# A change to a kernel

A Trainium2 kernel in raw Bass. Each change is traced through the code before it is run; then its result is given, and at the end why.

## The inputs

The reference program's inputs, by name, type and shape:

~~~text
x: float32 [8, 128, 512]
itok_B_9_3973: int32 [8]
condB_codebook: float32 [8]
L0_cond_conv_w: float32 [1, 1, 5]
L0_ffn_w_gate: float32 [1376, 512]
L0_ffn_w_up: float32 [1376, 512]
L0_ffn_w_down: float32 [512, 1376]
L1_cond_weight: float32 [512, 512]
L1_cond_scale_log: float32 [512, 4, 1]
L1_cond_lora_A: float32 [64, 512]
L1_cond_lora_B: float32 [512, 64]
L1_ffn_W_base: float32 [512, 512]
L1_ffn_b_base: float32 [512]
L1_ffn_lora_A: float32 [16, 8, 512]
L1_ffn_lora_B: float32 [16, 512, 8]
L1_ffn_router_W: float32 [16, 512]
L1_ffn_router_b: float32 [16]
L1_ffn_domain_prior: float32 [16]
L1_ffn_active: int32 [4]
~~~

## The kernel

This version passes the check below. Parts that the changes do not touch are left out, as marked.

~~~python
from contextlib import ExitStack
import concourse.bass as bass
from concourse import mybir
F32 = mybir.dt.float32
F32R = mybir.dt.float32r
BF16 = mybir.dt.bfloat16
I16 = mybir.dt.int16
I32 = mybir.dt.int32
ALU = mybir.AluOpType
ACT = mybir.ActivationFunctionType
AX = mybir.AxisListType
P = 128
NB, E, H = 8, 128, 512
F = 1376
KH = H // P
KF = -(-F // P)
FL = F - (KF - 1) * P
CHUNKS = [(0, 464), (464, 464), (928, 448)]
NC = len(CHUNKS)
NCB = 8
NT = NCB - 1
GROUP = 128
RANK0 = 64
LORA0_FACTOR = 32.0 / RANK0
NE, NACT, RK = 16, 4, 8
ZC = NACT * RK
ZL = ZC + NACT
ZS = 3 * ZC + 2
TAPS = 5
SMALL = NCB + TAPS + NB + NACT
NW = float(F * H)
QMAX = 127.0
EPS = 1e-5
ROUND = 1.5 * 2 ** 23
WARM_UP = 3
ROW_BLOCKS = (0, 2, 1, 3)
DOWN_PARTS = [(0, 3, P), (3, 3, P), (6, 2, P), (8, 2, P), (KF - 1, 1, FL)]
DOWN_BY_ACT = (0, 2, 3, 4)
def build(nc, x, small, w_gate_t, w_up_t, w_down_t, cond_w, scale_log, lora0, w_base_t, b_base,
          lora1, router, out):
    with ExitStack() as ctx:
        def sb(name, shape, dt=F32):
            return ctx.enter_context(nc.sbuf_tensor(name, shape, dt))
        def sem(name):
            return ctx.enter_context(nc.semaphore(name))
        bank = [ctx.enter_context(nc.psum_tensor(f"bank{i}", [P, 512], F32)) for i in range(8)]
        bank_hT = [bank[0][:].bitcast(BF16), bank[1][:].bitcast(BF16)]
        bank_down = bank[2]
        bank_xT = bank[3][:].bitcast(BF16)
        bank_zt = [bank[3], bank[1]]
        bank_zr = bank[3]
        bank_zs = [bank[3], bank[1]]
        bank_m = [bank[7], bank[6], bank[0], bank[1]]
        bank_ms = bank[2]
        bank_delta = bank[0:4]
        bank_cb = bank[4:8]
        bank_sel = bank[0]
        bank_b = bank[1]
        bank_conv = bank[2][:, 0:NB]
        bank_total = [bank[3][:, 0:KH], bank[5][:, 0:KH], bank[1][:, 0:len(DOWN_PARTS)]]
        bank_warm = bank[4]
        bank_g = [bank[4], bank[6]]
        bank_u = [bank[5], bank[7]]
        bank_y = [bank[i] for i in (4, 5, 6, 7, 2, 0, 4, 5)]
        xs = sb("xs", [P, NB, H])
        raw = [sb("raw_gate_down", [P, KF * H]), sb("raw_up", [P, KH * F])]
        raw_gate = raw[0][:, 0:KH * F].rearrange("p (k f) -> p k f", k=KH)
        raw_up = raw[1][:, :].rearrange("p (k f) -> p k f", k=KH)
        raw_down = raw[0][:, :].rearrange("p (j h) -> p j h", j=KF)
        cond = sb("cond", [P, KH, H])
        wbt = sb("wbt", [P, KH, H])
        lora_sb = sb("lora_sb", [P, 2, H])
        lora_a, lora_bt = lora_sb[0:RANK0, 0, :], lora_sb[0:RANK0, 1, :]
        slog = sb("slog", [P, KH, KH])
        small_sb = sb("small_sb", [P, SMALL])
        cb = small_sb[:, 0:NCB]
        cw = small_sb[:, NCB:NCB + TAPS]
        len_i = small_sb[:, NCB + TAPS:NCB + TAPS + NB].bitcast(I32)
        act_i = small_sb[:, NCB + TAPS + NB:SMALL].bitcast(I32)
        l1ab = sb("l1ab", [NE * RK, 2, H])
        l1a, l1b = l1ab[:, 0, :], l1ab[:, 1, :]
        rwp = sb("rwp", [NE, H + 2])
        rw, pr = rwp[:, 0:H], rwp[:, H:H + 2]
        bb = sb("bb", [1, H])
        t_iota = sb("t_iota", [P, H])
        diff = sb("diff", [P, P])
        pick = sb("pick", [P, NACT, RK])
        part = sb("part", [P, 1])
        ident = sb("ident", [P, P])
        ident_b = sb("ident_b", [P, P], BF16)
        fold_two = sb("fold_two", [P, ZL])
        fold_tmp = sb("fold_tmp", [P, ZL])
        ones = sb("ones", [P, P])
        bias_rows = sb("bias_rows", [1, ZS])
        low_row = sb("low_row", [P, 1])
        sign_row = sb("sign_row", [P, 1])
        tmp_row = sb("tmp_row", [P, 1])
        two_row = sb("two_row", [P, 1])
        cbm = sb("cbm", [P, 4])
        cbn = sb("cbn", [P, NCB])
        th = sb("th", [P, NT])
        step = sb("step", [P, NT])
        step_h = sb("step_h", [P, NT], F32R)
        step_l = sb("step_l", [P, NT])
        diag_h = sb("diag_h", [P, NB, P], F32R)
        diag_l = sb("diag_l", [P, NT, P], F32R)
        scl = sb("scl", [P, KH, KH])
        scl_inv = sb("scl_inv", [P, KH, KH])
        delta = sb("delta", [P, KH, H])
        fr = sb("fr", [P, 4, KH * H], F32R)
        mask = [fr[:, i, :].rearrange("p (k h) -> p k h", k=KH) for i in range(4)]
        x1t_h = fr[:, 0:2, :].rearrange("p a (b k e) -> p (a b) k e", b=4, k=KH)
        x1t_l = fr[:, 2:4, :].rearrange("p a (b k e) -> p (a b) k e", b=4, k=KH)
        table_use = sb("table_use", [P, 1])
        junk = sb("junk", [P, H])
        act_f = sb("act_f", [P, NACT])
        act_n = sb("act_n", [P, NACT])
        act8 = sb("act8", [P, NACT])
        sel_er = sb("sel_er", [P, ZS])
        sel_e = sb("sel_e", [NE, NACT])
# ... lines 121 to 124 left out
        b_high = fr[0:ZS, 3, 3 * H:4 * H]
        b_stack = sb("b_stack", [ZS, H], F32R)
        len_f = sb("len_f", [P, NB])
        len_r = sb("len_r", [P, NB])
# ... lines 129 to 138 left out
        s_u = sb("s_u", [P, NB])
        wsum = sb("wsum", [P, 3, len(DOWN_PARTS)])
        wtot = sb("wtot", [P, 3])
        wscale = sb("wscale", [P, 3])
# ... lines 143 to 182 left out
        zz_h = diag_l[:].rearrange("p t c -> p (t c)")[:, 0:NB * ZC].rearrange("p (b c) -> p b c", b=NB)
        zt = diag_h[0:ZS, :, :]
        ld_small, ld_lora, ld_slog, ld_exp = sem("ld_small"), sem("ld_lora"), sem("ld_slog"), sem("ld_exp")
        ld_cond = [sem(f"ld_cond{k}") for k in range(KH)]
# ... lines 187 to 189 left out
        ld_up = [sem(f"ld_up{k}") for k in range(KH)]
        ld_down = [sem(f"ld_down{i}") for i in range(len(DOWN_PARTS))]
        stored = sem("stored")
        iota_done = sem("iota_done")
        ident_done = sem("ident_done")
# ... lines 195 to 209 left out
        b_done = sem("b_done")
# ... lines 211 to 239 left out
        msh_done = sem("msh_done")
        msl_done = sem("msl_done")
        m_out = sem("m_out")
        mh_done = sem("mh_done")
        ml_done = sem("ml_done")
        xq_done = sem("xq_done")
        xt_ps = sem("xt_ps")
        xt_done = sem("xt_done")
        gu_ps = sem("gu_ps")
        silu_done = sem("silu_done")
        hmul_done = sem("hmul_done")
        hscale_done = sem("hscale_done")
        hint_done = sem("hint_done")
        hb_done = sem("hb_done")
        ht_ps = sem("ht_ps")
        ht_done = sem("ht_done")
        down_ps = sem("down_ps")
        x1_done = sem("x1_done")
        x1t_ps = sem("x1t_ps")
        x1h_done = sem("x1h_done")
        x1l_done = sem("x1l_done")
        zlt_ps = sem("zlt_ps")
        zlt_done = sem("zlt_done")
        zl_ps = sem("zl_ps")
        lmax_done = sem("lmax_done")
        ex_done = sem("ex_done")
        zs_done = sem("zs_done")
        zt_ps = sem("zt_ps")
        zt_done = sem("zt_done")
        y_ps = sem("y_ps")
        res_done = sem("res_done")
        dve_chain = sem("dve_chain")
        def chunk_no(b, c):
            return NC * b + c
        block = ctx.enter_context(nc.Block())
        @block.sync
        def _(sp):
            cond_v = cond_w.rearrange("(k p) h -> p k h", p=P)
            for k in range(KH):
                sp.dma_start(cond[:, k, :], cond_v[:, k, :]).then_inc(ld_cond[k], 16)
            sp.dma_start(l1ab[:], lora1).then_inc(ld_exp, 16)
            sp.dma_start(rwp[:], router).then_inc(ld_exp, 16)
            sp.dma_start(bb[:], b_base).then_inc(ld_exp, 16)
            sp.dma_start(wbt[:], w_base_t.rearrange("(k p) c -> p k c", p=P)).then_inc(ld_wbase, 16)
            for b in range(NB):
                sp.dma_start(xs[:, b, :], x[b]).then_inc(ld_x[b], 16)
            gate_v = w_gate_t.rearrange("(k p) f -> p k f", p=P)
            up_v = w_up_t.rearrange("(k p) f -> p k f", p=P)
            for k in range(KH):
                sp.dma_start(raw_gate[:, k, :], gate_v[:, k, :]).then_inc(ld_gate[k], 16)
            for k in range(KH):
                sp.dma_start(raw_up[:, k, :], up_v[:, k, :]).then_inc(ld_up[k], 16)
            sp.wait_ge(tern_out, NC)
            for i, (j0, n, rows) in enumerate(DOWN_PARTS):
                src = w_down_t[j0 * P:j0 * P + (n - 1) * P + rows, :].rearrange("(j p) h -> p j h", p=rows)
                sp.dma_start(raw_down[0:rows, j0:j0 + n, :], src).then_inc(ld_down[i], 16)
            for b in range(NB):
                sp.wait_ge(res_done, b + 1)
                sp.dma_start(out[b], xs[:, b, :]).then_inc(stored, 16)
            sp.wait_ge(stored, 16 * NB)
        @block.gpsimd
        def _(pool):
            pool.iota(diff[:], [[-1, P]], 0, 1, allow_small_or_imprecise_dtypes=True).then_inc(iota_done, 1)
            pool.iota(pick[:], [[0, NACT], [-1, RK]], 0, 1, allow_small_or_imprecise_dtypes=True).then_inc(iota_done, 1)
            pool.iota(part[:], [[0, 1]], 0, 1, allow_small_or_imprecise_dtypes=True).then_inc(iota_done, 1)
            pool.memset(sel_er[:], 0.0).then_inc(iota_done, 1)
            pool.iota(t_iota[:], [[1, H]], 0, 0, allow_small_or_imprecise_dtypes=True).then_inc(iota_done, 1)
            pool.memset(ones[:], 1.0).then_inc(iota_done, 1)
            pool.memset(bias_rows[:], 1.0).then_inc(iota_done, 1)
            pool.wait_ge(iota_done, 7)
            pool.memset(bias_rows[:, 0:3 * ZC], 0.0).then_inc(iota_done, 2)
            pool.tensor_scalar(low_row[:], part[:], float(2 * ZC), None, ALU.is_ge).then_inc(rows_done, 1)
            pool.tensor_scalar(tmp_row[:], part[:], float(3 * ZC), None, ALU.is_equal).then_inc(rows_done, 1)
            pool.wait_ge(rows_done, 2)
            pool.tensor_tensor(low_row[:], low_row[:], tmp_row[:], ALU.subtract).then_inc(rows_done, 1)
            pool.wait_ge(rows_done, 3)
            pool.tensor_scalar(sign_row[:], low_row[:], -2.0, 1.0, ALU.mult, ALU.add).then_inc(rows_done, 1)
            pool.tensor_scalar(two_row[:], part[:], float(3 * ZC), 1.0, ALU.is_lt, ALU.add).then_inc(rows_done, 1)
            pool.tensor_scalar(fold_two[:], diff[:, 0:ZL], 0.0, None, ALU.is_equal).then_inc(rows_done, 1)
            pool.tensor_scalar(fold_tmp[:], diff[:, 0:ZL], float(ZL), None, ALU.is_equal).then_inc(rows_done, 1)
            pool.wait_ge(rows_done, 7)
            pool.tensor_tensor(fold_two[:], fold_two[:], fold_tmp[:], ALU.add).then_inc(rows_done, 1)
            for k in range(0, KH, 2):
                pool.wait_ge(norm_step, k + 1)
                v = cond[:, k, :].rearrange("p (g i) -> p g i", g=KH)
                pool.tensor_tensor(v, v, scl_inv[:, k, :].unsqueeze(2).broadcast_to([P, KH, GROUP]),
                                   ALU.mult).then_inc(norm_done, 1)
            pool.wait_ge(ld_small, 16)
            pool.tensor_scalar(band[:], diff[:], -2.0, cw[:, 0:1], ALU.is_equal, ALU.mult).then_inc(band_step, 1)
            for i in range(1, TAPS):
                pool.tensor_scalar(band_t[:], diff[:], float(i - 2), cw[:, i:i + 1], ALU.is_equal,
                                   ALU.mult).then_inc(band_step, 1)
                pool.wait_ge(band_step, 2 * i)
                pool.tensor_tensor(band[:], band[:], band_t[:], ALU.add)\
                    .then_inc(band_step if i < TAPS - 1 else band_done, 1)
                if i < TAPS - 1:
                    pool.wait_ge(band_step, 2 * i + 1)
            pool.wait_ge(ch_done, 1)
            pool.tensor_tensor(m_l[:], wbt[:], m_h[:].bitcast(F32), ALU.subtract)\
                .then_inc(cl_done, 1)
            pool.wait_ge(delta_done, KH)
            for k in range(0, KH, 2):
                pool.wait_ge(value_done, k + 1)
                pool.tensor_tensor(cond[:, k, :], cond[:, k, :], delta[:, k, :], ALU.add).then_inc(weff_even, 1)
            for k in range(0, KH, 2):
                pool.wait_ge(wh_done, ROW_BLOCKS.index(k) + 1)
                pool.tensor_tensor(w_l[:, k, :], cond[:, k, :], w_h[:, k, :].bitcast(F32),
                                   ALU.subtract).then_inc(wl_even, 1)
            pool.wait_ge(xq_done, 1)
            for b in range(1, NB):
                pool.wait_ge(qx_done, 1 + b // 2)
                if b >= 2:
                    pool.wait_ge(xq_done, b)
                pool.tensor_scalar(junk[:], xs[:, b, :], gate[:, b:b + 1], qx[:, b:b + 1],
                                   ALU.mult, ALU.mult).then_inc(xf_done, 1)
                pool.wait_ge(xf_done, b)
                if b >= 2:
                    pool.wait_ge(xt_ps, b - 1)
                pool.tensor_scalar(xq_b[:, b % 2, :], junk[:], ROUND, ROUND, ALU.add,
                                   ALU.subtract).then_inc(xq_done, 1)
            for k in range(KH):
# ... lines 361 to 364 left out
        def _(act):
# ... lines 366 to 372 left out
            def diagonals(i):
                act.activation(diag_h[:, i, :], ident[:], ACT.Copy,
                               scale=step_h[:, i:i + 1].bitcast(F32)).then_inc(diag_done, 1)
                act.activation(diag_l[:, i, :], ident[:], ACT.Copy, scale=step_l[:, i:i + 1]).then_inc(diag_done, 1)
# ... lines 377 to 389 left out
            def weight_sum(i, k, src, rows=P):
                n = src.shape[1] * (src.shape[2] if len(src.shape) > 2 else 1)
                dst = junk_a[0:rows, 0:n]
                if k > 0:
                    act.wait_ge(wsum_done[i], k)
                elif i > 0:
                    act.wait_ge(wsum_done[i - 1], KH)
                if len(src.shape) > 2:
                    dst = dst.rearrange("p (j h) -> p j h", j=src.shape[1])
                act.activation(dst, src, ACT.Abs, accum_out=wsum[0:rows, i, k:k + 1]).then_inc(wsum_done[i], 1)
# ... lines 400 to 403 left out
            def weight_sum_up(k):
                act.wait_ge(ld_up[k], 16)
                weight_sum(1, k, raw_up[:, k, :])
            def rounded_chunk(i, c):
                n = i * NC + c
                f0, w = CHUNKS[c]
                act.wait_ge(winv_done, i + 1)
                if n >= 2:
                    act.wait_ge(tern_out, n - 1)
                src = (raw_gate, raw_up)[i]
                act.activation(tern_i[:, n % 2, 0:KH * w].rearrange("p (k f) -> p k f", k=KH),
                               src[:, :, f0:f0 + w], ACT.Copy, scale=winv[:, i:i + 1]).then_inc(tern_int, 1)
            weight_sum_up(0)
            for n, k in enumerate(ROW_BLOCKS):
                act.wait_ge(*((weff_even, k // 2 + 1) if k % 2 == 0 else (weff_odd, k // 2 + 1)))
                act.activation(w_h[:, k, :], cond[:, k, :], ACT.Copy).then_inc(wh_done, 1)
# ... lines 420 to 433 left out
            def x_evacuate(b):
                act.wait_ge(xt_ps, b + 1)
                if b >= 2:
                    act.wait_ge(gu_ps, NC * (b - 1))
                act.activation(xq_t[:, b % 2, :, :], bank_xT[:, 0:H].rearrange("p (k e) -> p k e", k=KH),
                               ACT.Copy).then_inc(xt_done, 1)
# ... lines 440 to 446 left out
            def weight_sum_down(i):
                j0, n, rows = DOWN_PARTS[i]
                act.wait_ge(ld_down[i], 16)
                weight_sum(2, i, raw_down[0:rows, j0:j0 + n, :], rows)
            def rounded_down(i):
                j0, n, rows = DOWN_PARTS[i]
                act.wait_ge(winv_done, 3)
                act.wait_ge(tern_out, 2 * NC + max(i - 1, 0))
                act.activation(tern_i[0:rows, i % 2, 0:n * H].rearrange("p (k f) -> p k f", k=n),
                               raw_down[0:rows, j0:j0 + n, :], ACT.Copy,
                               scale=winv[0:rows, 2:3]).then_inc(tern_int, 1)
            def silu_chunk(b, c):
                n = chunk_no(b, c)
                w = CHUNKS[c][1]
                act.wait_ge(gu_ps, n + 1)
                if n >= 2:
                    act.wait_ge(hmul_done, n - 1)
                act.activation(silu[:, n % 2, 0:w], bank_g[n % 2][:, 0:w], ACT.Silu,
                               scale=s_g[:, b:b + 1]).then_inc(silu_done, 1)
            def hidden_round(b):
                act.wait_ge(hscale_done, b + 1)
                if b >= 2:
                    act.wait_ge(hb_done, b - 1)
                act.activation(h_i[:, b % 2, :], hbuf[b % 2], ACT.Copy,
                               scale=hq[:, b:b + 1]).then_inc(hint_done, 1)
            def hidden_evacuate(b):
                for half, (j0, j1) in enumerate(((0, 6), (6, KF - 1))):
                    act.wait_ge(ht_ps, 2 * b + half + 1)
                    if b >= 2 and half == 0:
                        act.wait_ge(down_ps, b - 1)
                    src = bank_hT[half]
                    if half == 1:
                        act.activation(h_t[0:FL, b % 2, KF - 1, :], src[0:FL, (j1 - j0) * P:(j1 - j0 + 1) * P],
                                       ACT.Copy).then_inc(ht_done, 1)
                    act.activation(h_t[:, b % 2, j0:j1, :],
                                   src[:, 0:(j1 - j0) * P].rearrange("p (j e) -> p j e", e=P),
                                   ACT.Copy).then_inc(ht_done, 1)
            def m_high(k):
                act.wait_ge(m_out, k + 1)
                act.activation(m_h[:, k, :], m_full[:, k, :], ACT.Copy).then_inc(mh_done, 1)
            def x1_high(b):
                act.wait_ge(x1t_ps, b + 1)
                act.activation(x1t_h[:, b, :, :], bank_down[:].rearrange("p (k e) -> p k e", k=KH),
                               ACT.Copy).then_inc(x1h_done, 1)
# ... lines 491 to 533 left out
            for i in range(2):
                act.wait_ge(zt_ps, i + 1)
                act.activation(zt[:, 4 * i:4 * i + 4, :], bank_zs[i][0:ZS, :].rearrange("p (b e) -> p b e", b=4),
                               ACT.Copy).then_inc(zt_done, 1)
        @block.tensor
        def _(pe):
            def keep_clock(n):
                for i in range(n):
                    pe.matmul(bank_warm[:], ident[:], t_iota[:], start=True, stop=True)
            pe.wait_ge(ident_done, 2)
            pe.wait_ge(iota_done, 6)
            keep_clock(WARM_UP)
            pe.wait_ge(lora_scaled, 1)
            for k in range(KH):
                pe.matmul(bank_delta[k][:], lora_bt[:, k * P:(k + 1) * P], lora_a,
                          start=True, stop=True).then_inc(delta_ps, 1)
            keep_clock(WARM_UP)
            def weight_total(i, dst, parts):
                pe.wait_ge(wsum_done[i], parts)
                pe.matmul(dst, ones[:], wsum[:, i, 0:parts], start=True, stop=True).then_inc(wtot_ps, 1)
            def selection(k):
                if k == 0:
                    pe.wait_ge(sel_done, 2)
                    pe.wait_ge(ld_exp, 48)
                if k < KH:
                    pe.matmul(bank_sel[:, k * ZL:k * ZL + ZC], l1a[:, k * P:(k + 1) * P], sel_er[:, 0:ZC],
                              start=True, stop=True)
                    pe.matmul(bank_sel[:, k * ZL + ZC:(k + 1) * ZL], rw[:, k * P:(k + 1) * P], sel_e[:],
                              start=True, stop=True)
                else:
                    for i in range(2):
                        mm = pe.matmul(bank_sel[:, KH * ZL + i * NACT:KH * ZL + (i + 1) * NACT], pr_bc[:, i, :],
                                       sel_e[:], start=True, stop=True)
                    mm.then_inc(sel_ps, 1)
            pe.wait_ge(delta_done, KH)
            def codebook(t, k):
                pe.matmul(bank_cb[k][:], diag_h[:, t, :], mask[t % 4][:, k, :], start=(t == 0), stop=False)
                return pe.matmul(bank_cb[k][:], diag_l[:, t, :], mask[t % 4][:, k, :], start=False,
                                 stop=(t == NT - 1))
            for t in range(4):
# ... lines 574 to 589 left out
            pe.wait_ge(delta_done, 2)
            pe.matmul(bank_b[0:ZS, :], sel_er[:], l1b, start=True, stop=False)
            pe.matmul(bank_b[0:ZS, :], bias_rows[:], bb[:], start=False, stop=True).then_inc(b_ps, 1)
            def x_transposes(b):
                pe.wait_ge(xq_done, b + 1)
                pe.wait_ge(ident_done, 2)
                if b == 0:
                    pe.wait_ge(wtot_read, 1)
                else:
                    pe.wait_ge(xt_done, b)
                for k in range(KH):
                    mm = pe.transpose(bank_xT[:, k * P:(k + 1) * P], xq_b[:, b % 2, k * P:(k + 1) * P],
                                      ident_b[:])
                mm.then_inc(xt_ps, 1)
# ... lines 604 to 607 left out
            def fold(k):
                n = 0
                for w, c in ((w_h, m_h), (w_h, m_l), (w_l, m_h)):
                    for i, o in enumerate(ROW_BLOCKS):
                        if k == 0 and w is w_h:
                            pe.wait_ge(wh_done, i + 1)
                        elif k == 0:
                            pe.wait_ge((wl_even, wl_odd)[o % 2], o // 2 + 1)
                        mm = pe.matmul(bank_m[k][:], w[:, o, k * P:(k + 1) * P], c[:, o, :],
                                       start=(n == 0), stop=(n == 3 * KH - 1))
                        n += 1
                mm.then_inc(fold_ps, 1)
            for k in range(KH):
                if k == 1:
                    pe.wait_ge(band_done, 1)
                    pe.wait_ge(ymean_done, 1)
                    pe.matmul(bank_conv, band[:], ymean[:], start=True, stop=True).then_inc(conv_ps, 1)
                if k == 2:
                    pe.wait_ge(sel_read, 3)
# ... lines 627 to 631 left out
            def last_columns(dst, high, low):
                for k in range(KH):
                    if k < KH - 1:
                        pe.matmul(dst[0:2 * ZL, :], m_s[:, k, :], high(k), start=(k == 0), stop=False)
                    pe.matmul(dst[0:ZL, :], m_s[:, k, 0:ZL], low(k), start=False, stop=False)
                return pe.matmul(dst[0:2 * ZL, :], m_s[:, KH - 1, :], high(KH - 1), start=False, stop=True)
            pe.wait_ge(yexp_done, 1)
            last_columns(bank_ms, lambda o: w_h[:, o, :], lambda o: w_l[:, o, :]).then_inc(mst_ps, 1)
            x_transposes(0)
            def fold_last_columns():
                pe.wait_ge(mst_done, 1)
                pe.wait_ge(rows_done, 8)
                for k in range(KH):
                    mm = pe.matmul(bank_ms[:, k * ZL:(k + 1) * ZL], ms_t[:, k * P:(k + 1) * P],
                                   fold_two[0:2 * ZL, :], start=True, stop=True)
                mm.then_inc(folds_ps, 1)
            def gate_up(b, c):
                n = chunk_no(b, c)
                f0, w = CHUNKS[c]
                if c == 0:
                    pe.wait_ge(xt_done, b + 1)
                if b == 0:
                    pe.wait_ge(tern_out, NC + c + 1)
                if n == 0:
                    pe.wait_ge(wtot_read, 2)
                if n == 1:
                    pe.wait_ge(m_out, 2)
                if n >= 2:
                    pe.wait_ge(silu_done, n - 1)
                    pe.wait_ge(hmul_done, n - 1)
                for dst, w_t in ((bank_g[n % 2], tern_g), (bank_u[n % 2], tern_u)):
                    for k in range(KH):
                        mm = pe.matmul(dst[:, 0:w], xq_t[:, b % 2, k, :], w_t[:, k, f0:f0 + w],
                                       start=(k == 0), stop=(k == KH - 1))
                mm.then_inc(gu_ps, 1)
            def hidden_transposes(b):
                pe.wait_ge(hb_done, b + 1)
                for half, (j0, j1) in enumerate(((0, 6), (6, KF))):
                    if b == 0:
                        pe.wait_ge(m_out, KH)
                        pe.wait_ge(wtot_read, 3)
                    else:
                        pe.wait_ge(ht_done, 3 * (b - 1) + 1 + 2 * half)
                    for j in range(j0, j1):
                        rows = P if j < KF - 1 else FL
                        mm = pe.transpose(bank_hT[half][0:rows, (j - j0) * P:(j - j0 + 1) * P],
                                          h_b[:, b % 2, j * P:j * P + rows], ident_b[:])
                    mm.then_inc(ht_ps, 1)
            def down(b):
                if b == 0:
                    pe.wait_ge(msl_done, 1)
                else:
                    pe.wait_ge(x1l_done, b)
                pe.wait_ge(ht_done, 3 * (b + 1))
                firsts = [part[0] for part in DOWN_PARTS]
                for j in range(KF):
                    rows = P if j < KF - 1 else FL
                    if b == 0 and j in firsts:
                        pe.wait_ge(tern_out, 2 * NC + firsts.index(j) + 1)
                    mm = pe.matmul(bank_down[:], h_t[0:rows, b % 2, j, :], tern_d[0:rows, j, :],
                                   start=(j == 0), stop=(j == KF - 1))
                mm.then_inc(down_ps, 1)
            def x1_transposes(b):
                pe.wait_ge(x1_done, b + 1)
                for k in range(KH):
                    mm = pe.transpose(bank_down[:, k * P:(k + 1) * P], xs[:, b, k * P:(k + 1) * P], ident[:])
                mm.then_inc(x1t_ps, 1)
            def z_logits(half):
                b0 = 4 * half
                pe.wait_ge(x1l_done, b0 + 4)
                if half == 0:
                    pe.wait_ge(xt_done, NB)
                else:
                    pe.wait_ge(ht_done, 3 * NB)
                last_columns(bank_zt[half], lambda k: x1t_h[:, b0:b0 + 4, k, :],
                             lambda k: x1t_l[:, b0:b0 + 4, k, :]).then_inc(zlt_ps, 1)
            def z_rows():
                pe.wait_ge(zlt_done, 2)
                for b in range(NB):
                    mm = pe.matmul(bank_zr[:, b * ZL:(b + 1) * ZL], zlt[:, b * P:(b + 1) * P],
                                   fold_two[0:2 * ZL, :], start=True, stop=True)
                mm.then_inc(zl_ps, 1)
            def layer1(b):
                if b < 4:
                    n = chunk_no(NB - 1, NC - 1) - (1 if b // 2 != (NC * NB - 1) % 2 else 0)
                    pe.wait_ge(silu_done, n + 1)
                    pe.wait_ge(hmul_done, n + 1)
                elif b == 4:
                    pe.wait_ge(x1l_done, NB)
                elif b == 5:
                    pe.wait_ge(ht_done, 3 * NB)
                else:
                    pe.wait_ge(res_done, b - 5)
                pe.wait_ge(x1l_done, b + 1)
                if b == 0:
                    pe.wait_ge(ml_done, KH)
                n = 0
                for k in range(KH):
                    for a, m in ((x1t_h, m_h), (x1t_h, m_l), (x1t_l, m_h)):
                        pe.matmul(bank_y[b][:], a[:, b, k, :], m[:, k, :], start=(n == 0), stop=False)
                        n += 1
            def experts(b):
                pe.wait_ge(zt_done, b // 4 + 1)
                pe.wait_ge(b_done, 1)
                pe.matmul(bank_y[b][:], zt[:, b, :], b_stack[:], start=False, stop=True).then_inc(y_ps, 1)
            for b in range(NB):
                gate_up(b, 0)
                if b == 0:
                    fold_last_columns()
                if b >= 3:
                    x1_transposes(b - 2)
                gate_up(b, 1)
                if b == 1:
                    pe.wait_ge(m_out, KH)
                    weight_total(2, bank_total[2], len(DOWN_PARTS))
                if b == 2:
                    down(0)
                if b >= 1:
                    hidden_transposes(b - 1)
                if b + 1 < NB:
                    x_transposes(b + 1)
                if b == 2:
                    x1_transposes(0)
                gate_up(b, 2)
                if b >= 2:
                    down(b - 1)
            last = NB - 1
            layer1(0)
            x1_transposes(last - 1)
            hidden_transposes(last)
            layer1(1)
            down(last)
            layer1(2)
            x1_transposes(last)
            z_logits(0)
            z_logits(1)
            layer1(3)
            z_rows()
            layer1(4)
            layer1(5)
            pe.wait_ge(zs_done, 1)
            for b in range(NB):
                mm = pe.transpose(bank_zs[b // 4][0:ZS, (b % 4) * P:(b % 4 + 1) * P], zstack[:, b, :], ident[:])
                if b % 4 == 3:
                    mm.then_inc(zt_ps, 1)
            for b in range(NB):
                if b >= 6:
                    layer1(b)
                experts(b)
        @block.vector
        def _(dve):
            links = [0]
            def link(ins):
                links[0] += 1
                ins.then_inc(dve_chain, 1)
                dve.wait_ge(dve_chain, links[0])
            dve.memset(wsum[:], 0.0).then_inc(eps_done, 1)
            link(dve.memset(eps12[:], 1e-12))
            dve.wait_ge(iota_done, 1)
            dve.tensor_scalar(ident[:], diff[:], 0.0, None, ALU.is_equal).then_inc(ident_done, 1)
            dve.tensor_scalar(ident_b[:], diff[:], 0.0, None, ALU.is_equal).then_inc(ident_done, 1)
            dve.wait_ge(ld_small, 16)
            link(dve.tensor_reduce(cbm[:, 0:1], cb, AX.X, ALU.max, apply_absolute_value=True))
            link(dve.tensor_scalar(cbm[:, 1:2], cbm[:, 0:1], 1e-8, None, ALU.max))
            link(dve.reciprocal(cbm[:, 2:3], cbm[:, 1:2]))
            link(dve.tensor_scalar(cbn[:], cb, cbm[:, 2:3], None, ALU.mult))
            link(dve.tensor_tensor(th[:], cbn[:, 0:NT], cbn[:, 1:NCB], ALU.add))
            dve.tensor_tensor(step[:], cbn[:, 1:NCB], cbn[:, 0:NT], ALU.subtract)
            link(dve.tensor_scalar(th[:], th[:], 0.5, None, ALU.mult))
            def t(i):
                return th[:, i:i + 1]
            link(dve.tensor_copy(step_h[:], step[:]))
            dve.tensor_tensor(step_l[:], step[:], step_h[:].bitcast(F32), ALU.subtract).then_inc(step_done, 1)
            dve.tensor_tensor(t(1), t(1), t(3), ALU.min)
            link(dve.tensor_tensor(t(5), t(5), t(3), ALU.max))
            dve.tensor_tensor(t(0), t(0), t(1), ALU.min)
            dve.tensor_tensor(t(6), t(6), t(5), ALU.max)
            dve.tensor_scalar(t(2), t(2), t(1), t(3), ALU.max, ALU.min)
            link(dve.tensor_scalar(t(4), t(4), t(3), t(5), ALU.max, ALU.min))
            link(dve.tensor_copy(act_f[:], act_i))
            dve.tensor_scalar(act_n[:], act_f[:], 0.0, float(NE), ALU.is_lt, ALU.mult)
            link(dve.tensor_copy(len_f[:], len_i))
            link(dve.tensor_tensor(act_f[:], act_f[:], act_n[:], ALU.add))
            link(dve.tensor_scalar(act_f[:], act_f[:], 0.0, float(NE - 1), ALU.max, ALU.min))
            dve.reciprocal(len_r[:], len_f[:])
            link(dve.tensor_scalar(act8[:], act_f[:], float(RK), None, ALU.mult))
            dve.wait_ge(iota_done, 4)
            act8_rep = act8[:].unsqueeze(2).broadcast_to([P, NACT, RK])
            for i in range(3):
                dve.tensor_tensor(sel_er[:, i * ZC:(i + 1) * ZC].rearrange("p (a r) -> p a r", a=NACT),
                                  pick[:], act8_rep, ALU.is_equal)
            dve.tensor_tensor(sel_e[:], part[0:NE, 0:1].broadcast_to([NE, NACT]), act_f[0:NE, :],
                              ALU.is_equal).then_inc(sel_done, 1)
            dve.wait_ge(scl_done, 1)
            link(dve.reciprocal(scl_inv[:], scl[:]))
            for k in range(KH):
                dve.wait_ge(delta_ps, k + 1)
                dve.wait_ge(ld_cond[k], 16)
                dve.tensor_tensor(cond[:, k, :], bank_delta[k][:], cond[:, k, :], ALU.add).then_inc(norm_step, 1)
                if k % 2 == 1:
                    dve.wait_ge(norm_step, k + 1)
                    v = cond[:, k, :].rearrange("p (g i) -> p g i", g=KH)
                    dve.tensor_tensor(v, v, scl_inv[:, k, :].unsqueeze(2).broadcast_to([P, KH, GROUP]),
                                      ALU.mult).then_inc(norm_done, 1)
                if k == 1:
# ... lines 837 to 839 left out
            def x_sum(b):
                dve.wait_ge(ld_x[b], 16)
                link(dve.scalar_tensor_tensor(junk[:], t_iota[:], len_f[:, b:b + 1], xs[:, b, :], ALU.is_lt,
                                              ALU.mult, accum_out=ysum[:, b:b + 1]))
            for i in range(NT):
# ... lines 845 to 850 left out
            def weight_scale(i, src):
                dve.wait_ge(wtot_ps, i + 1)
                dve.tensor_reduce(wtot[:, i:i + 1], src, AX.X, ALU.add).then_inc(wtot_read, 1)
                dve.wait_ge(wtot_read, i + 1)
                link(dve.tensor_scalar(wscale[:, i:i + 1], wtot[:, i:i + 1], 1.0 / NW, EPS, ALU.mult, ALU.max))
                dve.tensor_scalar(w127[:, i:i + 1], wscale[:, i:i + 1], 1.0 / QMAX, None, ALU.mult)
                dve.reciprocal(winv[:, i:i + 1], wscale[:, i:i + 1]).then_inc(winv_done, 1)
                dve.wait_ge(winv_done, i + 1)
            def ternary(i, dst, src, n_before, rows=P, rounded_by_act=0):
                n = src.shape[1] * src.shape[2]
                tmp = tern_i[0:rows, n_before % 2, 0:n].rearrange("p (k f) -> p k f", k=src.shape[1])
                if rounded_by_act:
                    dve.wait_ge(tern_int, rounded_by_act)
                else:
                    if n_before >= 1:
                        dve.wait_ge(tern_out, n_before)
                    link(dve.tensor_scalar(tmp, src, winv[0:rows, i:i + 1], None, ALU.mult))
                dve.tensor_scalar(dst, tmp, 1.0, -1.0, ALU.min, ALU.max).then_inc(tern_out, 1)
            def x_max(b0, b1):
                link(dve.tensor_reduce(rmax[:, b0:b1], xs[:, b0:b1, :], AX.X, ALU.max, apply_absolute_value=True))
            def ternary_chunk(i, c, rounded_by_act=0):
                f0, w = CHUNKS[c]
                ternary(i, (tern_g, tern_u)[i][:, :, f0:f0 + w], (raw_gate, raw_up)[i][:, :, f0:f0 + w],
                        i * NC + c, rounded_by_act=rounded_by_act)
            for k in range(KH):
# ... lines 876 to 878 left out
                dve.scalar_tensor_tensor(v, bank_cb[k][:].rearrange("p (g i) -> p g i", g=KH), cbn[:, 0:1],
                                         scl[:, k, :].unsqueeze(2).broadcast_to([P, KH, GROUP]),
                                         ALU.add, ALU.mult).then_inc(value_done, 1)
            dve.wait_ge(delta_done, KH)
            dve.wait_ge(value_done, KH)
            for k in range(1, KH, 2):
                dve.tensor_tensor(cond[:, k, :], cond[:, k, :], delta[:, k, :], ALU.add).then_inc(weff_odd, 1)
            for i, k in enumerate(ROW_BLOCKS):
                if k % 2 == 1:
                    dve.wait_ge(wh_done, i + 1)
# ... lines 889 to 907 left out
            def x_scales(b0, b1):
                o = slice(b0, b1)
                link(dve.tensor_tensor(arow[:, o], rmax[:, o], gate[:, o], ALU.mult))
                link(dve.tensor_scalar(arow[:, o], arow[:, o], EPS, None, ALU.max))
                link(dve.reciprocal(qx[:, o], arow[:, o]))
                dve.tensor_scalar(s_g[:, o], arow[:, o], w127[:, 0:1], None, ALU.mult)
                dve.tensor_scalar(s_u[:, o], arow[:, o], w127[:, 1:2], None, ALU.mult)
                dve.tensor_scalar(qx[:, o], qx[:, o], QMAX, None, ALU.mult).then_inc(qx_done, 1)
                dve.wait_ge(qx_done, 1 + b0 // 2)
            dve.wait_ge(yexp_done, 1)
            link(dve.tensor_scalar(yexp[:], yexp[:], 1.0, None, ALU.add))
            link(dve.reciprocal(gate[:], yexp[:]))
            x_scales(0, 2)
            def x_quantise(b):
                link(dve.tensor_scalar(xq_i[:, b % 2, :], xs[:, b, :], gate[:, b:b + 1], qx[:, b:b + 1],
                                       ALU.mult, ALU.mult))
                dve.tensor_copy(xq_b[:, b % 2, :], xq_i[:, b % 2, :]).then_inc(xq_done, 1)
# ... lines 925 to 927 left out
            def stacked_b():
                dve.wait_ge(b_full_done, 1)
                dve.wait_ge(rows_done, 5)
                link(dve.tensor_copy(b_high, b_full[:]))
                link(dve.tensor_scalar(b_full[:], b_full[:], low_row[0:ZS, :], None, ALU.mult))
                dve.scalar_tensor_tensor(b_stack[:], b_high.bitcast(F32), sign_row[0:ZS, :], b_full[:],
                                         ALU.mult, ALU.add).then_inc(b_done, 1)
                dve.wait_ge(lp_done, 1)
                link(dve.tensor_tensor(log_prior[:], log_prior[:], lg[:, 1, :], ALU.add))
            x_max(2, 4)
            x_scales(2, 4)
            def ternary_down(i):
                j0, n, rows = DOWN_PARTS[i]
                ternary(2, tern_d[0:rows, j0:j0 + n, :], raw_down[0:rows, j0:j0 + n, :], 2 * NC + i,
                        rows, rounded_by_act=4 + DOWN_BY_ACT.index(i) if i in DOWN_BY_ACT else 0)
            def hidden_chunk(b, c):
# ... lines 944 to 953 left out
                dve.wait_ge(hmul_done, n + 1)
                link(dve.tensor_reduce(hmax[:, b % 2, c:c + 1], hs, AX.X, ALU.max, apply_absolute_value=True))
            def hidden_scale(b):
                o = slice(b, b + 1)
                link(dve.tensor_reduce(hred[:, o], hmax[:, b % 2, :], AX.X, ALU.max))
                link(dve.tensor_scalar(harow[:, o], hred[:, o], s_u[:, o], EPS, ALU.mult, ALU.max))
                link(dve.reciprocal(hrec[:, o], harow[:, o]))
                dve.tensor_scalar(hq[:, o], hrec[:, o], QMAX, s_u[:, o], ALU.mult, ALU.mult)\
                    .then_inc(hscale_done, 1)
            def hidden_bf16(b):
                dve.wait_ge(hint_done, b + 1)
                if b >= 2:
                    dve.wait_ge(ht_ps, 2 * (b - 1))
                dve.tensor_copy(h_b[:, b % 2, :], h_i[:, b % 2, :]).then_inc(hb_done, 1)
            def residual(b):
                o = slice(b, b + 1)
                link(dve.tensor_scalar(s_d[:, o], harow[:, o], w127[:, 2:3], None, ALU.mult))
                dve.wait_ge(down_ps, b + 1)
                dve.scalar_tensor_tensor(xs[:, b, :], bank_down[:], s_d[:, o], xs[:, b, :],
                                         ALU.mult, ALU.add).then_inc(x1_done, 1)
            def x1_low(b):
                dve.wait_ge(x1h_done, b + 1)
                dve.tensor_tensor(x1t_l[:, b, :, :], bank_down[:].rearrange("p (k e) -> p k e", k=KH),
                                  x1t_h[:, b, :, :].bitcast(F32), ALU.subtract).then_inc(x1l_done, 1)
# ... lines 978 to 983 left out
                    hidden_chunk(b, 0)
                if b == 0:
                    dve.wait_ge(msh_done, 1)
                    dve.tensor_tensor(ms_l, bank_ms[:, 0:KH * ZL].rearrange("p (k c) -> p k c", k=KH),
                                      ms_h.bitcast(F32), ALU.subtract).then_inc(msl_done, 1)
                if b == 1:
                    ternary_down(0)
                if b >= 3:
                    x1_low(b - 2)
                if b < NB:
                    hidden_chunk(b, 1)
                if b == 2:
                    x1_low(0)
                    x_scales(4, 6)
                if b == 1:
                    ternary_down(1)
                    ternary_down(2)
                if b < NB:
                    hidden_chunk(b, 2)
                    hidden_scale(b)
                if b == 0:
                    x_max(5, 6)
                    weight_scale(2, bank_total[2])
                if b == 1:
                    ternary_down(3)
                    ternary_down(4)
                    x_max(4, 5)
                if 2 <= b <= NB:
                    residual(b - 1)
                if b == 2:
                    x_max(6, NB)
                    x_scales(6, NB)
                if b == 5:
                    stacked_b()
            dve.wait_ge(ml_done, KH)
            dve.wait_ge(zl_ps, 1)
            link(dve.tensor_copy(zl[:], bank_zr[:, 0:NB * ZL].rearrange("p (b c) -> p b c", b=NB)))
            link(dve.tensor_tensor(lg[:], zl[:, :, ZC:ZL], log_prior[:].unsqueeze(1).broadcast_to([P, NB, NACT]),
                                   ALU.add))
            link(dve.tensor_reduce(lmax[:], lg[:], AX.X, ALU.max))
            dve.tensor_tensor(lg[:], lg[:], lmax[:].unsqueeze(2).broadcast_to([P, NB, NACT]),
                              ALU.subtract).then_inc(lmax_done, 1)
            dve.wait_ge(ex_done, 1)
            link(dve.tensor_reduce(esum[:], ex[:], AX.X, ALU.add))
            link(dve.reciprocal(esum[:], esum[:]))
            link(dve.tensor_tensor(alpha[:], ex[:], esum[:].unsqueeze(2).broadcast_to([P, NB, NACT]), ALU.mult))
            for a in range(NACT):
                ins = dve.tensor_tensor(zz[:, :, a * RK:(a + 1) * RK], zl[:, :, a * RK:(a + 1) * RK],
                                        alpha[:, :, a:a + 1].broadcast_to([P, NB, RK]), ALU.mult)
            link(ins)
            link(dve.tensor_copy(zz_h[:], zz[:]))
            dve.memset(zstack[:, :, 3 * ZC:ZS], 1.0)
            high = zz_h[:].bitcast(F32)
            dve.tensor_copy(zstack[:, :, 0:ZC], high)
            dve.tensor_copy(zstack[:, :, 2 * ZC:3 * ZC], high)
            dve.tensor_tensor(zstack[:, :, ZC:2 * ZC], zz[:], high, ALU.subtract).then_inc(zs_done, 1)
            for b in range(NB):
                dve.wait_ge(y_ps, b + 1)
                dve.tensor_tensor(xs[:, b, :], bank_y[b][:], xs[:, b, :], ALU.add).then_inc(res_done, 1)
def kernel(x, itok_B_9_3973, condB_codebook, L0_cond_conv_w, L0_ffn_w_gate, L0_ffn_w_up, L0_ffn_w_down,
           L1_cond_weight, L1_cond_scale_log, L1_cond_lora_A, L1_cond_lora_B, L1_ffn_W_base, L1_ffn_b_base,
           L1_ffn_lora_A, L1_ffn_lora_B, L1_ffn_router_W, L1_ffn_router_b, L1_ffn_domain_prior, L1_ffn_active):
    import numpy as np
    import concourse.bacc as bacc
    from concourse.bass_utils import run_bass_kernel_spmd
    n = np.asarray
    layout = {
        "x": n(x),
        "small": np.concatenate([n(condB_codebook), n(L0_cond_conv_w).reshape(TAPS),
                                 n(itok_B_9_3973).view(np.float32), n(L1_ffn_active).view(np.float32)]),
        "w_gate_t": n(L0_ffn_w_gate).T,
        "w_up_t": n(L0_ffn_w_up).T,
        "w_down_t": n(L0_ffn_w_down).T,
        "cond_w": n(L1_cond_weight),
        "scale_log": n(L1_cond_scale_log).reshape(KH, P, KH).transpose(1, 0, 2),
        "lora0": np.stack([n(L1_cond_lora_A), n(L1_cond_lora_B).T], axis=1),
        "w_base_t": n(L1_ffn_W_base).T,
        "b_base": n(L1_ffn_b_base).reshape(1, H),
        "lora1": np.stack([n(L1_ffn_lora_A).reshape(NE * RK, H),
                           n(L1_ffn_lora_B).transpose(0, 2, 1).reshape(NE * RK, H)], axis=1),
        "router": np.concatenate([n(L1_ffn_router_W), n(L1_ffn_domain_prior).reshape(NE, 1),
                                  n(L1_ffn_router_b).reshape(NE, 1)], axis=1),
    }
    nc = bacc.Bacc("TRN2", target_bir_lowering=False, num_devices=1)
    arrays, args = {}, {}
    for name, a in layout.items():
        a = np.ascontiguousarray(a)
        arrays[f"in_{name}"] = a
        args[name] = nc.dram_tensor(f"in_{name}", a.shape, mybir.dt.from_np(a.dtype), kind="ExternalInput").ap()
    args["out"] = nc.dram_tensor("out_x", (NB, E, H), F32, kind="ExternalOutput").ap()
    build(nc, **args)
    r = run_bass_kernel_spmd(nc, [arrays], core_ids=[0])
    return r.results[0]["out_x"]
~~~

## The check

Each version is built for the chip and then run in the instruction-level simulator with its race detector on. The run must end, and the outputs must be finite and agree with the reference within bounds. A version can fail by a data race, a semaphore race, a deadlock, NaN or inf, wrong values, a read of memory that it has not written, or a refusal by the build. The simulator fills memory that was never written with NaN and refuses most reads of bytes that still belong to an earlier tile. The race detector takes semaphore waits and drains, with what follows from them, as order. Queue order serves between TensorE's matmuls and transposes, except in the row-tile case below; on another engine it does not order a compute instruction's write after an earlier compute instruction's read, whatever the distance. It also counts as data races, when nothing orders them, two engines on one PSUM bank and 32-partition quadrant, reads included; two matmuls from different row tiles of one tiling mode into one bank and quadrant; and two Pool instructions in which different Q7 cores both read or both write the same 16 partitions, the cores being counted from each operand's start partition. A wait on an engine's compute instruction covers its earlier compute instructions. Most reads of SBUF or PSUM bytes last written under another tensor's name are refused, padding included.

## Change 1, to the kernel above

~~~diff
--- before.py
+++ after.py
@@ -35,6 +35,7 @@
 WARM_UP = 3
 ROW_BLOCKS = (0, 2, 1, 3)
 DOWN_PARTS = [(0, 3, P), (3, 3, P), (6, 2, P), (8, 2, P), (KF - 1, 1, FL)]
+RESULTS = [(b, 0, H) for b in range(NB - 1)] + [(NB - 1, 0, H // 2), (NB - 1, H // 2, H)]
 DOWN_BY_ACT = (0, 2, 3, 4)
 def build(nc, x, small, w_gate_t, w_up_t, w_down_t, cond_w, scale_log, lora0, w_base_t, b_base,
           lora1, router, out):
@@ -293,10 +294,10 @@
             for i, (j0, n, rows) in enumerate(DOWN_PARTS):
                 src = w_down_t[j0 * P:j0 * P + (n - 1) * P + rows, :].rearrange("(j p) h -> p j h", p=rows)
                 sp.dma_start(raw_down[0:rows, j0:j0 + n, :], src).then_inc(ld_down[i], 16)
-            for b in range(NB):
-                sp.wait_ge(res_done, b + 1)
-                sp.dma_start(out[b], xs[:, b, :]).then_inc(stored, 16)
-            sp.wait_ge(stored, 16 * NB)
+            for n, (b, h0, h1) in enumerate(RESULTS):
+                sp.wait_ge(res_done, n + 1)
+                sp.dma_start(out[b, :, h0:h1], xs[:, b, h0:h1]).then_inc(stored, 16)
+            sp.wait_ge(stored, 16 * len(RESULTS))
         @block.gpsimd
         def _(pool):
             pool.iota(diff[:], [[-1, P]], 0, 1, allow_small_or_imprecise_dtypes=True).then_inc(iota_done, 1)
@@ -711,7 +712,7 @@
                     mm = pe.matmul(bank_zr[:, b * ZL:(b + 1) * ZL], zlt[:, b * P:(b + 1) * P],
                                    fold_two[0:2 * ZL, :], start=True, stop=True)
                 mm.then_inc(zl_ps, 1)
-            def layer1(b):
+            def layer1(b, h0=0, h1=H):
                 if b < 4:
                     n = chunk_no(NB - 1, NC - 1) - (1 if b // 2 != (NC * NB - 1) % 2 else 0)
                     pe.wait_ge(silu_done, n + 1)
@@ -728,12 +729,13 @@
                 n = 0
                 for k in range(KH):
                     for a, m in ((x1t_h, m_h), (x1t_h, m_l), (x1t_l, m_h)):
-                        pe.matmul(bank_y[b][:], a[:, b, k, :], m[:, k, :], start=(n == 0), stop=False)
+                        pe.matmul(bank_y[b][:, h0:h1], a[:, b, k, :], m[:, k, h0:h1], start=(n == 0), stop=False)
                         n += 1
-            def experts(b):
+            def experts(b, h0=0, h1=H):
                 pe.wait_ge(zt_done, b // 4 + 1)
                 pe.wait_ge(b_done, 1)
-                pe.matmul(bank_y[b][:], zt[:, b, :], b_stack[:], start=False, stop=True).then_inc(y_ps, 1)
+                pe.matmul(bank_y[b][:, h0:h1], zt[:, b, :], b_stack[:, h0:h1], start=False,
+                          stop=True).then_inc(y_ps, 1)
             for b in range(NB):
                 gate_up(b, 0)
                 if b == 0:
@@ -774,10 +776,10 @@
                 mm = pe.transpose(bank_zs[b // 4][0:ZS, (b % 4) * P:(b % 4 + 1) * P], zstack[:, b, :], ident[:])
                 if b % 4 == 3:
                     mm.then_inc(zt_ps, 1)
-            for b in range(NB):
+            for b, h0, h1 in RESULTS:
                 if b >= 6:
-                    layer1(b)
-                experts(b)
+                    layer1(b, h0, h1)
+                experts(b, h0, h1)
         @block.vector
         def _(dve):
             links = [0]
@@ -1037,9 +1039,10 @@
             dve.tensor_copy(zstack[:, :, 0:ZC], high)
             dve.tensor_copy(zstack[:, :, 2 * ZC:3 * ZC], high)
             dve.tensor_tensor(zstack[:, :, ZC:2 * ZC], zz[:], high, ALU.subtract).then_inc(zs_done, 1)
-            for b in range(NB):
-                dve.wait_ge(y_ps, b + 1)
-                dve.tensor_tensor(xs[:, b, :], bank_y[b][:], xs[:, b, :], ALU.add).then_inc(res_done, 1)
+            for n, (b, h0, h1) in enumerate(RESULTS):
+                dve.wait_ge(y_ps, n + 1)
+                dve.tensor_tensor(xs[:, b, h0:h1], bank_y[b][:, h0:h1], xs[:, b, h0:h1],
+                                  ALU.add).then_inc(res_done, 1)
 def kernel(x, itok_B_9_3973, condB_codebook, L0_cond_conv_w, L0_ffn_w_gate, L0_ffn_w_up, L0_ffn_w_down,
            L1_cond_weight, L1_cond_scale_log, L1_cond_lora_A, L1_cond_lora_B, L1_ffn_W_base, L1_ffn_b_base,
            L1_ffn_lora_A, L1_ffn_lora_B, L1_ffn_router_W, L1_ffn_router_b, L1_ffn_domain_prior, L1_ffn_active):
~~~

### Trace

1. The diff, in order.
   - A constant `RESULTS` is added: seven entries (b, 0, 512) for b = 0..6, then (7, 0, 256) and (7, 256, 512), nine in all.
   - SP: the store loop runs over `RESULTS`. It waits `res_done` n + 1, copies `xs[:, b, h0:h1]` to `out[b, :, h0:h1]`, and ends with a wait on `stored` for 16 * 9 = 144.
   - PE: `layer1` takes `h0, h1`, with output `bank_y[b][:, h0:h1]` and moving operand `m[:, k, h0:h1]`.
   - PE: `experts` takes `h0, h1`, with output `bank_y[b][:, h0:h1]` and moving operand `b_stack[:, h0:h1]`.
   - PE: the final loop runs over `RESULTS`.
   - DVE: the final add runs over `RESULTS`, with wait `y_ps` n + 1, a read of `bank_y[b][:, h0:h1]`, a write of `xs[:, b, h0:h1]` and an increment of `res_done`.

2. Semaphore counts. `experts` increments `y_ps` once per entry, so nine times. DVE waits for 1..9 and increments `res_done` nine times. SP waits for 1..9. `stored` receives 9 * 16 = 144, and only that full total is waited for, so no partial count is used. Every wait has enough increments before it, and no cycle appears: PE waits on `res_done` only for b - 5, which is 1 for b = 6 and 2 for b = 7. Both are met by entries 0 and 1, whose `experts` are issued earlier. Deadlock is closed.

3. Do the waits indexed by b still mean the same now that the loops count n? Entries 0..6 have n = b. For b = 7, `pe.wait_ge(res_done, b - 5)` asks for 2, meaning that DVE has finished entry 1, the read of `bank_y[1]`, which is bank 5. `bank_y[7]` is also bank 5. For b = 6, the wait is for 1, the read of `bank_y[0]`, which is bank 4, and `bank_y[6]` is bank 4. The reuse from the earlier batch is ordered.

4. Operand legality. `m_h[:, k, 0:256]` and `m_h[:, k, 256:512]` are contiguous in their last dimension. The output is 256 fp32, which is 1 KiB inside one 2 KiB bank, starting at byte 0 or 1024. `b_stack` is declared `[ZS, H]`, so both halves are in bounds, and its writer `stacked_b` covers all of it before `b_done`. `m_l` and `m_h` are waited for through `ml_done` at `layer1(0)`. No new name is read that lacks a writer. The DRAM side is a row of 1 KiB with a stride of 2 KiB and the shape [128, 256] on both sides. This closes.

5. Accumulation bits. `layer1(7, 0, 256)` issues twelve matmuls, the first with `start=True`. `experts(7, 0, 256)` ends the group. Only then does `layer1(7, 256, 512)` issue its first matmul with `start=True` in bank 5. The Trainium skill's PSUM page says that such a first matmul clears the bits of the whole bank on the quadrants written, but not the data. The first half receives no further matmul, so its sums stay. The second half's first matmul overwrites columns 256..511, and the eleven others and `experts` add to them. The arithmetic is right for both halves.

6. SBUF between DVE, SP and PE for batch 7. DVE writes `xs[:, 7, 0:256]` and increments `res_done` to 8, and SP then reads exactly those columns. DVE's next write is `xs[:, 7, 256:512]`, which is disjoint from the DMA's read. PE's earlier read of `xs[:, 7, :]` in `x1_transposes(last)` comes before the `y_ps` increments on the same queue, and a wait on `y_ps` covers it. This closes.

7. Is PE kept off bank 5 while DVE reads the first half? The two streams after entry 7 of `RESULTS`, counting from 0, are as follows.
   - PE: `experts(7, 0, 256)` brings `y_ps` to 8. Next comes `layer1(7, 256, 512)`. Since b is neither under 4, nor 4, nor 5, its waits are `res_done` >= 2 and `x1l_done` >= 8. The first was already needed by `layer1(7, 0, 256)`, and the second is long past. No further wait stands before the first matmul into `bank_y[7][:, 256:512]`.
   - DVE: `dve.wait_ge(y_ps, 8)`, then the add reading `bank_y[7][:, 0:256]`, which brings `res_done` to 8.

   The DVE read follows the `y_ps` increment, and the thirteen matmuls of the second half follow it too, on the other engine. Ordering them would take a PE wait for `res_done` >= 8, or a DVE wait for `y_ps` >= 9 before its first read. PE asks for 2, and DVE asks for 8.

8. Could another wait give that order? In the second trip `experts` waits `zt_done` for 7 // 4 + 1 = 2 and `b_done` for 1. Both are old, and both come after the twelve matmuls anyway. `zt_done` comes from the scalar queue before any of the final adds. No printed line after `y_ps` = 8 ties PE to DVE's eighth add.

9. Do the disjoint columns help? The PSUM page says that a TensorE write and a VectorE read in one bank and one 32-partition quadrant at the same time collide, disjoint columns included, and that the chip reports `PSUM_COLLISION` rather than stalling. Both accesses cover all 128 partitions of bank 5, so all four quadrants are shared. The check counts this pair as a data race.

10. Do the earlier entries show the same pattern? In the final loop, entries 0..5 only have `experts` left, each in its own bank: 4, 5, 6, 7, 2, 0. While DVE reads bank 4 for entry 0, PE writes bank 5. Entry 6 writes bank 4 after `res_done` >= 1, and entry 7's first half writes bank 5 after `res_done` >= 2. While DVE reads bank 4 for entry 6, PE is in bank 5. Before the change no bank was written again after its own `y_ps` increment without a `res_done` wait. Splitting batch 7 inside one bank creates the only case, and it is new.

11. Weighing. Counts, bounds, accumulation bits and SBUF traffic all close. The second-half matmuls of batch 7 in bank 5 and DVE's read of the first half in the same bank have no order between them on any schedule, and they are adjacent in time as well. The values themselves would come out right in a simulator without collision effects, so wrong values are not expected first. The forecast is a data race, in the form of a PSUM bank conflict.

Verdict before the run: it fails with a data race (chance of passing: 3 in 100).

### Result

The version failed with a data race.

~~~text
PsumBankConflict: PSUM bank conflict (core 0): DVE READ(bank5) and the earlier PE WRITE(bank5) both use PSUM bank 5, partitions 0-31, and nothing orders them: the earlier instruction is PE instruction #723 and engine DVE is only synchronized with PE instructions through #710.
Prior Instruction I-1482 :  PE Matmult wait:S[b_done]>=1 out=[dt.float32@bank5_set+256:[[512, 128], [1, 256]]] in=[dt.float32r@b_stack_set+256:[[512, 98], [1, 256]], dt.float32r@diag_h_set+896:[[1024, 98], [1, 128]]] start_tensor_calc=False stop_tensor_calc=True tile_size=(128, 128) tile_position=(0, 0)  update:S[y_ps]++1
Current Instruction I-2029 : DVE TensorTensor wait:S[y_ps]>=8 out=[dt.float32@xs_set+3584:[[4096, 128], [1, 256]]] in=[dt.float32@bank5_set:[[512, 128], [1, 256]], dt.float32@xs_set+3584:[[4096, 128], [1, 256]]] op=AluOpType.add  update:S[res_done]++1
~~~

## Trying a fix

Step 7 found it: the DVE add waiting for `y_ps` >= 8 is ordered through PE #710, while the second half's thirteen matmuls, #711 to #723, write bank 5 freely. Giving that half bank 3, last read before `zt_done` 1, separates them and keeps the overlap.

~~~diff
--- before.py
+++ after.py
@@ -63,5 +63,5 @@
         bank_g = [bank[4], bank[6]]
         bank_u = [bank[5], bank[7]]
-        bank_y = [bank[i] for i in (4, 5, 6, 7, 2, 0, 4, 5)]
+        bank_y = [bank[i] for i in (4, 5, 6, 7, 2, 0, 4, 5, 3)]
         xs = sb("xs", [P, NB, H])
         raw = [sb("raw_gate_down", [P, KF * H]), sb("raw_up", [P, KH * F])]
@@ -730,10 +730,11 @@
                 for k in range(KH):
                     for a, m in ((x1t_h, m_h), (x1t_h, m_l), (x1t_l, m_h)):
-                        pe.matmul(bank_y[b][:, h0:h1], a[:, b, k, :], m[:, k, h0:h1], start=(n == 0), stop=False)
+                        pe.matmul(bank_y[b + (h0 > 0)][:, h0:h1], a[:, b, k, :], m[:, k, h0:h1],
+                                  start=(n == 0), stop=False)
                         n += 1
             def experts(b, h0=0, h1=H):
                 pe.wait_ge(zt_done, b // 4 + 1)
                 pe.wait_ge(b_done, 1)
-                pe.matmul(bank_y[b][:, h0:h1], zt[:, b, :], b_stack[:, h0:h1], start=False,
+                pe.matmul(bank_y[b + (h0 > 0)][:, h0:h1], zt[:, b, :], b_stack[:, h0:h1], start=False,
                           stop=True).then_inc(y_ps, 1)
             for b in range(NB):
@@ -1042,5 +1043,5 @@
             for n, (b, h0, h1) in enumerate(RESULTS):
                 dve.wait_ge(y_ps, n + 1)
-                dve.tensor_tensor(xs[:, b, h0:h1], bank_y[b][:, h0:h1], xs[:, b, h0:h1],
+                dve.tensor_tensor(xs[:, b, h0:h1], bank_y[b + (h0 > 0)][:, h0:h1], xs[:, b, h0:h1],
                                   ALU.add).then_inc(res_done, 1)
 def kernel(x, itok_B_9_3973, condB_codebook, L0_cond_conv_w, L0_ffn_w_gate, L0_ffn_w_up, L0_ffn_w_down,
~~~

Only the entry with h0 = 256 selects index 8, bank 3; all others keep their banks. PE's `zt_done` waits in earlier `experts` calls order ACT's last bank 3 read before the new writes, and `zs_done` orders DVE's `bank_zr` read. The first matmul restarts accumulation, and DVE reads only the written columns. Counts do not change. A left-out late user of bank 3 is the small remaining risk, so a pass is expected. Chance of passing: 95 in 100.

The patched version passed the check.

The run confirms that no reported conflict remains with the second half in bank 3; the patched version was not run on a chip. The patch cures the fault and gives up neither the split nor its overlap. No wait was added: PE's earlier `zt_done` >= 1 wait follows the scalar queue's last printed read of bank 3. The pass removes the forecast's doubt about left-out users of that bank as far as this check sees. No other printed place needs mending.

## Why change 1 failed

The rule that decides the case is that disjoint columns give no protection: the Trainium skill's PSUM page guards by bank and quadrant. In the passing kernel `experts(7)` was PE's last write to bank 5, and the earlier reuse of that bank waited for `res_done` >= 2. A chip could be harmed as well: that page reports a collision error and wrong reads when such accesses overlap (not run).

The trace in hindsight. The forecast was right. Step 7 decided it by comparing `res_done` >= 2 with the needed 8, and step 9 supplied the bank rule.

Step 8 is false in "`zt_done` comes from the scalar queue before any of the final adds": `b // 4 + 1` asks for 2 only from `experts(4)`, so the adds of results 0 to 3 need only `zt_done` >= 1 and may precede the second increment. The conclusion stands, since `zt_done` gives no wait on DVE's eighth add. The same semaphore serves the patched version in another way: its first increment follows the scalar queue's read of bank 3, which the second half then takes over.

To carry over. When one result is split into column halves and another engine reads the first, check that the halves use different PSUM banks, or that the later matmuls wait for the earlier read, or that the read waits for the later matmuls. Either wait gives up the overlap. When a half moves to another bank, find that bank's other uses on other engines and the waits that order them, and recheck a reuse wait such as `b - 5`.
